# A change to a kernel

A Trainium2 kernel in Tile for eight cores. Each change is traced through the code before it is run; then its result is given, and at the end why.

## The inputs

From the reference program:

~~~python
kernel_name = 'mk_prb_d1_jaxref_r4_f7141c'
~~~

The reference program's inputs, by name, type and shape, before any split over the cores:

~~~text
L0_attn_input_tensor: bfloat16 [8, 512, 256]
L0_attn_ln_gamma: bfloat16 [256]
L0_attn_ln_beta: bfloat16 [256]
L0_attn_W_in: bfloat16 [256, 1160]
L0_attn_b_in: bfloat16 [1160]
L0_attn_A_log: bfloat16 [8]
L0_attn_D_skip: bfloat16 [8]
L0_attn_dt_bias: bfloat16 [8]
L0_attn_W_out: bfloat16 [512, 256]
L0_attn_b_out: bfloat16 [256]
L0_ffn_Wq: bfloat16 [256, 256]
L0_ffn_bq: bfloat16 [256]
L0_ffn_Wk: bfloat16 [256, 256]
L0_ffn_bk: bfloat16 [256]
L0_ffn_Wv: bfloat16 [256, 256]
L0_ffn_bv: bfloat16 [256]
L0_ffn_Wo: bfloat16 [256, 256]
L0_ffn_bo: bfloat16 [256]
L0_ffn_router_w: bfloat16 [256, 1]
L0_ffn_router_b: bfloat16 [1]
L0_ffn_W1: bfloat16 [4, 256, 1024]
L0_ffn_b1: bfloat16 [4, 1024]
L0_ffn_W2: bfloat16 [4, 1024, 256]
L0_ffn_b2: bfloat16 [4, 256]
L0_ffn_ln1_g: bfloat16 [256]
L0_ffn_ln1_b: bfloat16 [256]
L0_ffn_ln2_g: bfloat16 [256]
L0_ffn_ln2_b: bfloat16 [256]
~~~

## The kernel

This version passes the check below.

~~~python
from concourse import bass, mybir
from concourse.bass import MemoryType
BF = mybir.dt.bfloat16
F32 = mybir.dt.float32
F16 = mybir.dt.float16
I32 = mybir.dt.int32
ACT = mybir.ActivationFunctionType
OP = mybir.AluOpType
AX = mybir.AxisListType
EPS = 1e-5
def input_shard_spec():
    return {"L0_attn_input_tensor": (("core_a", "core_b", "hbm"), None, None)}
def bc(ap, dim, n):
    s = list(ap.shape)
    return ap.unsqueeze(dim).broadcast_to(s[:dim] + [n] + s[dim:])
def kernel(tc, ins, outs):
    nc = tc.nc
    V, S, T, G = nc.vector, nc.scalar, nc.tensor, nc.gpsimd
    A = {k[8:]: v for k, v in ins.items() if k.startswith("L0_attn_")}
    F = {k[7:]: v for k, v in ins.items() if k.startswith("L0_ffn_")}
    x_in = A["input_tensor"]
    import contextlib
    es = contextlib.ExitStack()
    with es:
        cst = es.enter_context(tc.tile_pool(name="cst", bufs=1))
        sm = es.enter_context(tc.tile_pool(name="sm", bufs=2))
        es_a = contextlib.ExitStack()
        pha = es_a.enter_context(tc.tile_pool(name="pha", bufs=1))
        wk = es_a.enter_context(tc.tile_pool(name="wk", bufs=2))
        def ct(shape, dt, name):
            return cst.tile(shape, dt, name=name, tag=name)
        def at(shape, dt, name):
            return pha.tile(shape, dt, name=name, tag=name)
        x_sb = ct([128, 4, 256], BF, "x_sb")
        def load_w(name, src, eng, kd, n):
            t = (at if name in ("win", "wq", "wkk", "wv", "wout") else ct)([128, kd, n], BF, name)
            eng.dma_start(out=t[:], in_=src.rearrange("(k p) n -> p k n", p=128))
            return t
        vr = ct([16, 128], BF, "vr")
        def row(r, src, n):
            nc.sync.dma_start(out=vr[r:r + n, :], in_=src.rearrange("(r c) -> r c", c=128))
        def bcast(name, src, n):
            t = ct([128, n], BF, name)
            nc.sync.dma_start(out=t[:], in_=bc(src, 0, 128))
            return t
        for tb in range(4):
            (nc.sync if tb % 2 == 0 else nc.scalar).dma_start(out=x_sb[:, tb, :], in_=x_in[0, tb * 128:(tb + 1) * 128, :])
        wq = load_w("wq", F["Wq"][:, :], nc.scalar, 2, 256)
        wkk = load_w("wkk", F["Wk"][:, :], nc.scalar, 2, 256)
        row(0, A["ln_gamma"][:], 2)
        row(2, A["ln_beta"][:], 2)
        row(6, F["bq"][:], 2)
        row(8, F["bk"][:], 2)
        row(10, F["bv"][:], 2)
        win = at([128, 2, 1160], BF, "win")
        nc.sync.dma_start(out=win[:, :, 1024:1160], in_=A["W_in"][:, 1024:1160].rearrange("(k p) n -> p k n", p=128))
        row(4, A["b_in"][1024:1152], 1)
        nc.sync.dma_start(out=vr[5:6, 0:64], in_=A["b_in"][1088:1152].unsqueeze(0))
        nc.sync.dma_start(out=vr[5:6, 64:128], in_=A["b_in"][1024:1088].unsqueeze(0))
        dtb_b = bcast("dtb_b", A["dt_bias"][:], 8)
        binc_b = bcast("binc_b", A["b_in"][1024:1160], 136)
        alog_b = bcast("alog_b", A["A_log"][:], 8)
        vr2 = ct([32, 128], BF, "vr2")
        wv = load_w("wv", F["Wv"][:, :], nc.sync, 2, 256)
        nc.sync.dma_start(out=win[:, :, 512:1024], in_=A["W_in"][:, 512:1024].rearrange("(k p) n -> p k n", p=128))
        dsk_b = bcast("dsk_b", A["D_skip"][:], 8)
        bin_b = bcast("bin_b", A["b_in"][512:1024], 512)
        brow = ct([128, 1024], BF, "brow")
        V.memset(brow[:], 0.0)
        nc.sync.dma_start(out=brow[0:1, 0:512], in_=A["b_in"][0:512].unsqueeze(0))
        nc.sync.dma_start(out=win[:, :, 0:512], in_=A["W_in"][:, 0:512].rearrange("(k p) n -> p k n", p=128))
        wo = load_w("wo", F["Wo"][:, :], nc.sync, 2, 256)
        wout = load_w("wout", A["W_out"][:, :], nc.sync, 4, 256)
        nc.sync.dma_start(out=brow[0:1, 512:768], in_=F["bo"][:].unsqueeze(0))
        nc.sync.dma_start(out=brow[0:1, 768:1024], in_=A["b_out"][:].unsqueeze(0))
        nc.sync.dma_start(out=brow[1:2, 768:1024], in_=F["ln2_b"][:].unsqueeze(0))
        g1_b = bcast("g1_b", F["ln1_g"][:], 256)
        b1l_b = bcast("b1l_b", F["ln1_b"][:], 256)
        g2_b = bcast("g2_b", F["ln2_g"][:], 256)
        rw_b = bcast("rw_b", F["router_w"].rearrange("a b -> (a b)"), 256)
        nc.sync.dma_start(out=vr2[:], in_=F["b1"].rearrange("e (r c) -> (e r) c", c=128))
        rb_b = bcast("rb_b", F["router_b"][:], 1)
        b2r = ct([128, 1024], BF, "b2r")
        V.memset(b2r[:], 0.0)
        nc.sync.dma_start(out=b2r[0:1, :], in_=F["b2"].rearrange("e n -> (e n)").unsqueeze(0))
        w1 = ct([128, 4, 2, 1024], BF, "w1")
        w2 = ct([128, 4, 8, 256], BF, "w2")
        for e in range(4):
            nc.sync.dma_start(out=w1[:, e], in_=F["W1"][e].rearrange("(k p) n -> p k n", p=128))
            nc.sync.dma_start(out=w2[:, e], in_=F["W2"][e].rearrange("(k p) n -> p k n", p=128))
        S.preload_act_table_set("natural_log_exp_and_others")
        one_bf = ct([128, 128], BF, "one_bf")
        V.memset(one_bf[:], 1.0)
        warm = ct([128, 512], BF, "warm")
        V.memset(warm[:], 1.0)
        one_h = ct([128, 128], F16, "one_h")
        V.memset(one_h[:], 1.0)
        ident = ct([128, 128], BF, "ident")
        G.affine_select(out=ident[:], in_=one_bf[:], pattern=[[-1, 128]], compare_op=OP.is_equal, fill=0.0, base=0, channel_multiplier=1)
        row0 = ct([128, 128], BF, "row0")
        G.affine_select(out=row0[:], in_=one_bf[:], pattern=[[0, 128]], compare_op=OP.is_ge, fill=0.0, base=0, channel_multiplier=-1)
        row1 = ct([128, 128], BF, "row1")
        G.affine_select(out=row1[:], in_=one_bf[:], pattern=[[0, 128]], compare_op=OP.is_ge, fill=0.0, base=1, channel_multiplier=-1)
        tri_bf = ct([128, 128], BF, "tri_bf")
        G.affine_select(out=tri_bf[:], in_=one_bf[:], pattern=[[1, 128]], compare_op=OP.is_ge, fill=0.0, base=0, channel_multiplier=-1)
        tri_h = ct([128, 128], F16, "tri_h")
        G.affine_select(out=tri_h[:], in_=one_h[:], pattern=[[1, 128]], compare_op=OP.is_ge, fill=0.0, base=0, channel_multiplier=-1)
        u_h = ct([128, 128], F16, "u_h")
        G.affine_select(out=u_h[:], in_=one_h[:], pattern=[[-1, 128]], compare_op=OP.is_gt, fill=0.0, base=0, channel_multiplier=1)
        hm = ct([128, 8], F32, "hm")
        V.memset(hm[:], 1.0)
        G.affine_select(out=hm[:], in_=hm[:], pattern=[[-16, 8]], compare_op=OP.is_ge, fill=0.0, base=0, channel_multiplier=1)
        G.affine_select(out=hm[:], in_=hm[:], pattern=[[16, 8]], compare_op=OP.is_ge, fill=0.0, base=15, channel_multiplier=-1)
        nhalf = ct([128, 8], F32, "nhalf")
        V.memset(nhalf[:], -0.5)
        def ln_stats(src, name, n):
            st = ct([128, n, 6], F32, name + "st")
            mv = ct([128, n, 2], F32, name + "mv")
            for i in range(n):
                V.bn_stats(out=st[:, i, :], in_=src(i))
            for i in range(n):
                V.bn_aggr(out=mv[:, i, :], in_=st[:, i, :])
            return mv
        psA = es_a.enter_context(tc.tile_pool(name="psA", bufs=3, space=MemoryType.PSUM))
        psS = es_a.enter_context(tc.tile_pool(name="psS", bufs=2, space=MemoryType.PSUM))
        psO = es_a.enter_context(tc.tile_pool(name="psO", bufs=1, space=MemoryType.PSUM))
        def pA(dt=F32, n=512):
            return psA.tile([128, n], dt, name="pA", tag="pA")
        wm = psS.tile([128, 4, 256], F32, name="sc", tag="sc")
        for i in range(14):
            T.matmul(wm[:, 0:2, :], lhsT=one_bf[:], rhs=warm[:], start=True, stop=True)
        mv = ln_stats(lambda i: x_sb[:, i, :], "x", 4)
        rs = ct([128, 8], F32, "rs")
        ve = ct([128, 8], F32, "ve")
        V.tensor_scalar(out=ve[:, 0:4], in0=mv[:, :, 1], scalar1=EPS, scalar2=None, op0=OP.add)
        V.scalar_tensor_tensor(out=ve[:, 4:8], in0=ve[:, 0:4], scalar=EPS, in1=mv[:, :, 1], op0=OP.mult, op1=OP.add)
        S.activation(out=ve[:], in_=ve[:], func=ACT.Ln)
        S.activation(out=rs[:], in_=ve[:], func=ACT.Exp, scale=-0.5)
        xn = ct([128, 4, 256], F32, "xn")
        xnb = at([128, 4, 256], BF, "xnb")
        nmb = at([128, 4, 256], BF, "nmb")
        for i in range(4):
            V.tensor_scalar(out=xnb[:, i, :], in0=x_sb[:, i, :], scalar1=mv[:, i, 0:1], scalar2=rs[:, i:i + 1], op0=OP.subtract, op1=OP.mult)
        xT = at([128, 2, 512], BF, "xT")
        uT = at([128, 2, 512], BF, "uT")
        for kd in range(2):
            pt = pA(BF, 1024)
            for tb in range(4):
                T.transpose(pt[:, tb * 128:(tb + 1) * 128], xnb[:, tb, kd * 128:(kd + 1) * 128], ident[:])
            S.copy(out=xT[:, kd, :], in_=pt[:, 0:512])
        vc = ct([128, 16], F32, "vc")
        pt = pA(BF, 1024)
        T.transpose(pt[:, 0:12], vr[0:12, :], ident[0:12, 0:12])
        V.tensor_copy(out=vc[:, 0:12], in_=pt[:, 0:12])
        b1c = ct([128, 32], F32, "b1c")
        def do_b1c():
            pt = pA(BF, 1024)
            T.transpose(pt[:, 0:32], vr2[:], ident[0:32, 0:32])
            V.tensor_copy(out=b1c[:], in_=pt[:, 0:32])
        bq4 = ct([128, 2], F32, "bq4")
        V.tensor_scalar(out=bq4[:], in0=vc[:, 6:8], scalar1=0.25, scalar2=None, op0=OP.mult)
        qT = at([128, 2, 512], BF, "qT")
        kT = at([128, 2, 512], BF, "kT")
        kz = at([128, 16, 512], BF, "kz")
        vaug = at([128, 4, 16, 17], BF, "vaug")
        G.memset(vaug[:], 1.0)
        def proj_fm(w, m):
            p = pA()
            for kd in range(2):
                T.matmul(p[:], lhsT=w[:, kd, m * 128:(m + 1) * 128], rhs=xT[:, kd, :], start=(kd == 0), stop=(kd == 1))
            return p
        def do_kz(h):
            V.tensor_scalar(out=kz[:, h, :], in0=kT[:, h // 8, :], scalar1=hm[:, h % 8:h % 8 + 1], scalar2=None, op0=OP.mult)
        def do_q(m):
            p = proj_fm(wq, m)
            S.activation(out=qT[:, m, :], in_=p[:], func=ACT.Identity, bias=bq4[:, m:m + 1], scale=0.25)
        def do_k(m):
            p = proj_fm(wkk, m)
            V.tensor_scalar(out=kT[:, m, :], in0=p[:], scalar1=vc[:, 8 + m:9 + m], scalar2=None, op0=OP.add)
        def do_v(kb):
            p = pA()
            for kd in range(2):
                T.matmul(p[:, 0:256], lhsT=xT[:, kd, kb * 128:(kb + 1) * 128], rhs=wv[:, kd, :], start=(kd == 0), stop=(kd == 1))
            S.copy(out=vaug[:, kb, :, 0:16], in_=p[:, 0:256].rearrange("p (h d) -> p h d", d=16))
        do_q(0)
        do_k(0)
        wmb = psO.tile([128, 2, 8, 17], F32, name="o", tag="o")
        wmf = wmb[:].rearrange("p a b c -> p (a b c)")
        for i in range(16):
            T.matmul(wmf[:, 0:256], lhsT=one_bf[:], rhs=warm[:, 0:256], start=True, stop=True)
        for h in range(3):
            do_kz(h)
        for i in range(4):
            V.tensor_scalar(out=nmb[:, i, :], in0=x_sb[:, i, :], scalar1=mv[:, i, 0:1], scalar2=rs[:, 4 + i:5 + i], op0=OP.subtract, op1=OP.mult)
        for kb in range(4):
            do_v(kb)
        for kd in range(2):
            pt = pA(BF, 1024)
            for tb in range(4):
                T.transpose(pt[:, tb * 128:(tb + 1) * 128], nmb[:, tb, kd * 128:(kd + 1) * 128], ident[:])
            S.activation(out=uT[:, kd, :], in_=pt[:, 0:512], func=ACT.Identity, scale=vc[:, kd:kd + 1], bias=vc[:, 2 + kd:3 + kd])
        btm = at([128, 4, 128], BF, "btm")
        G.memset(btm[:], 0.0)
        dtp = ct([128, 4, 8], F32, "dtp")
        dbias = ct([128, 8], F32, "dbias")
        V.tensor_tensor(out=dbias[:], in0=binc_b[:, 128:136], in1=dtb_b[:], op=OP.add)
        for tb in range(4):
            p = pA()
            for kd in range(2):
                T.matmul(p[:, 0:136], lhsT=uT[:, kd, tb * 128:(tb + 1) * 128], rhs=win[:, kd, 1024:1160], start=(kd == 0), stop=(kd == 1))
            V.tensor_tensor(out=dtp[:, tb, :], in0=p[:, 128:136], in1=dbias[:], op=OP.add)
            V.tensor_tensor(out=btm[:, tb, 0:64], in0=p[:, 0:64], in1=binc_b[:, 0:64], op=OP.add)
        aneg = ct([128, 8], F32, "aneg")
        S.activation(out=aneg[:], in_=alog_b[:], func=ACT.Exp)
        dab = ct([128, 32], F32, "dab")
        dtv = ct([128, 4, 8], F32, "dtv")
        dtf = dtp[:].rearrange("p a b -> p (a b)")
        V.scalar_tensor_tensor(out=dab[:], in0=dtf, scalar=-1.0, in1=dtf, op0=OP.mult, op1=OP.min)
        S.activation(out=dab[:], in_=dab[:], func=ACT.Exp)
        S.activation(out=dab[:], in_=dab[:], func=ACT.Ln, bias=1.0)
        V.scalar_tensor_tensor(out=dtv[:].rearrange("p a b -> p (a b)"), in0=dtf, scalar=0.0, in1=dab[:], op0=OP.max, op1=OP.add)
        dta = ct([128, 4, 8], F16, "dta")
        dtt = ct([128, 4, 8], F32, "dtt")
        V.tensor_tensor(out=dtt[:], in0=dtv[:], in1=bc(aneg[:], 1, 4), op=OP.mult)
        V.tensor_scalar(out=dta[:], in0=dtt[:], scalar1=-1.0, scalar2=-60000.0, op0=OP.mult, op1=OP.max)
        pd = pA()
        dflat = dta[:].rearrange("p a b -> p (a b)")
        T.matmul(pd[:, 0:32], lhsT=tri_h[:], rhs=dflat, start=True, stop=True)
        T.matmul(pd[:, 32:64], lhsT=u_h[:], rhs=dflat, start=True, stop=True)
        T.matmul(pd[:, 64:96], lhsT=one_h[:], rhs=dflat, start=True, stop=True)
        dec = ct([128, 3, 4, 8], F32, "dec")
        S.activation(out=dec[:].rearrange("p a b c -> p (a b c)"), in_=pd[:, 0:96], func=ACT.Exp)
        attn = ct([128, 4, 256], BF, "attn")
        aT = ct([128, 2, 512], BF, "aT")
        x1 = ct([128, 4, 256], F32, "x1")
        x1T = ct([128, 2, 512], BF, "x1T")
        keys = ct([128, 4], F32, "keys")
        msk = ct([128, 4, 4], F32, "msk")
        l1 = ct([128, 4, 2], F32, "l1")
        rs1 = ct([128, 4], F32, "rs1")
        def ln1_a(tb, ps):
            pt = ps(BF, 1024)
            for kd in range(2):
                T.transpose(pt[:, kd * 128:(kd + 1) * 128], attn[:, tb, kd * 128:(kd + 1) * 128], ident[:])
            for kd in range(2):
                V.tensor_scalar(out=aT[:, kd, tb * 128:(tb + 1) * 128], in0=pt[:, kd * 128:(kd + 1) * 128], scalar1=vc[:, 10 + kd:11 + kd], scalar2=None, op0=OP.add)
            p = ps()
            T.matmul(p[:, 0:256], lhsT=row0[:], rhs=brow[:, 512:768], start=True, stop=False)
            for kd in range(2):
                T.matmul(p[:, 0:256], lhsT=aT[:, kd, tb * 128:(tb + 1) * 128], rhs=wo[:, kd, :], start=False, stop=(kd == 1))
            V.tensor_tensor(out=x1[:, tb, :], in0=p[:, 0:256], in1=xn[:, tb, :], op=OP.add)
            st = sm.tile([128, 6], F32, name="st", tag="st")
            V.bn_stats(out=st[:], in_=x1[:, tb, :])
            V.bn_aggr(out=l1[:, tb, :], in_=st[:])
        def rstd(dst, mvs, n):
            v2 = sm.tile([128, 4], F32, name="v2", tag="v2")
            V.tensor_scalar(out=v2[:, 0:n], in0=mvs, scalar1=EPS, scalar2=None, op0=OP.add)
            G.tensor_tensor(out=dst, in0=v2[:, 0:n], in1=nhalf[:, 0:n], op=OP.pow)
        def ln1_b(tb, ps, x1b_on_act):
            V.scalar_tensor_tensor(out=x1[:, tb, :], in0=x1[:, tb, :], scalar=l1[:, tb, 0:1], in1=g1_b[:], op0=OP.subtract, op1=OP.mult)
            V.scalar_tensor_tensor(out=x1[:, tb, :], in0=x1[:, tb, :], scalar=rs1[:, tb:tb + 1], in1=b1l_b[:], op0=OP.mult, op1=OP.add)
            x1b = sm.tile([128, 256], BF, name="x1b", tag="x1b")
            if x1b_on_act:
                S.copy(out=x1b[:], in_=x1[:, tb, :])
            else:
                G.tensor_copy(out=x1b[:], in_=x1[:, tb, :])
            pt = ps(BF, 1024)
            for kd in range(2):
                T.transpose(pt[:, kd * 128:(kd + 1) * 128], x1b[:, kd * 128:(kd + 1) * 128], ident[:])
            dst = x1T[:, :, tb * 128:(tb + 1) * 128]
            src = pt[:, 0:256].rearrange("p (k t) -> p k t", k=2)
            if x1b_on_act:
                S.copy(out=dst, in_=src)
            else:
                V.tensor_copy(out=dst, in_=src)
            kj = sm.tile([128, 256], F32, name="kj", tag="kj")
            V.scalar_tensor_tensor(out=kj[:], in0=x1[:, tb, :], scalar=1.0, in1=rw_b[:], op0=OP.mult, op1=OP.mult, accum_out=keys[:, tb:tb + 1])
        def router(half):
            hs = slice(half * 2, half * 2 + 2)
            kk = sm.tile([128, 2], F32, name="kk", tag="kk")
            V.tensor_scalar(out=kk[:], in0=keys[:, hs], scalar1=rb_b[:, 0:1], scalar2=None, op0=OP.add)
            ki = sm.tile([128, 2], I32, name="ki", tag="ki")
            kf = sm.tile([128, 2], F32, name="kf", tag="kf")
            gt = sm.tile([128, 2], F32, name="gt", tag="gt")
            V.tensor_copy(out=ki[:], in_=kk[:])
            V.tensor_copy(out=kf[:], in_=ki[:])
            V.tensor_tensor(out=gt[:], in0=kf[:], in1=kk[:], op=OP.is_gt)
            V.tensor_tensor(out=ki[:], in0=kf[:], in1=gt[:], op=OP.subtract)
            V.tensor_scalar(out=ki[:], in0=ki[:], scalar1=3, scalar2=None, op0=OP.bitwise_and)
            V.tensor_copy(out=kf[:], in_=ki[:])
            for e in range(4):
                V.tensor_scalar(out=msk[:, e, hs], in0=kf[:], scalar1=float(e), scalar2=None, op0=OP.is_equal)
        fill = []
        wcb = at([128, 2, 128], BF, "wcb")
        G.tensor_copy(out=wcb[:, :, 0:64], in_=win[:, :, 1088:1152])
        G.tensor_copy(out=wcb[:, :, 64:128], in_=win[:, :, 1024:1088])
        bT = at([128, 512], BF, "bT")
        cT = at([128, 512], BF, "cT")
        G.memset(bT[64:128, :], 0.0)
        def do_bc():
            p = pA()
            for kd in range(2):
                T.matmul(p[:], lhsT=win[:, kd, 1024:1152], rhs=uT[:, kd, :], start=(kd == 0), stop=(kd == 1))
            V.tensor_scalar(out=bT[0:64, :], in0=p[0:64, :], scalar1=vc[0:64, 4:5], scalar2=None, op0=OP.add)
            p = pA()
            for kd in range(2):
                T.matmul(p[:], lhsT=wcb[:, kd, :], rhs=uT[:, kd, :], start=(kd == 0), stop=(kd == 1))
            V.tensor_scalar(out=cT[:], in0=p[:], scalar1=vc[:, 5:6], scalar2=None, op0=OP.add)
        xs = at([128, 4, 512], BF, "xs")
        sz = at([128, 4, 512], BF, "sz")
        dtx = at([128, 4, 512], BF, "dtx")
        dtxe = at([128, 4, 512], BF, "dtxe")
        xd = at([128, 4, 512], BF, "xd")
        ded = ct([128, 4, 8], F32, "ded")
        def hv(ap):
            return ap.rearrange("p (h d) -> p h d", d=64)
        def do_xs(tb):
            if tb == 0:
                V.tensor_tensor(out=ded[:], in0=dec[:, 1], in1=dtv[:], op=OP.mult)
            p = pA()
            for kd in range(2):
                T.matmul(p[:], lhsT=uT[:, kd, tb * 128:(tb + 1) * 128], rhs=win[:, kd, 512:1024], start=(kd == 0), stop=(kd == 1))
            V.tensor_tensor(out=xs[:, tb, :], in0=p[:], in1=bin_b[:], op=OP.add)
            G.tensor_tensor(out=hv(dtx[:, tb, :]), in0=hv(xs[:, tb, :]), in1=bc(dtv[:, tb, :], 2, 64), op=OP.mult)
            G.tensor_tensor(out=hv(dtxe[:, tb, :]), in0=hv(xs[:, tb, :]), in1=bc(ded[:, tb, :], 2, 64), op=OP.mult)
            G.tensor_tensor(out=hv(xd[:, tb, :]), in0=hv(xs[:, tb, :]), in1=bc(dsk_b[:], 2, 64), op=OP.mult)
        def do_z(tb):
            p = pA()
            T.matmul(p[:], lhsT=row0[:], rhs=brow[:, 0:512], start=True, stop=False)
            for kd in range(2):
                T.matmul(p[:], lhsT=uT[:, kd, tb * 128:(tb + 1) * 128], rhs=win[:, kd, 0:512], start=False, stop=(kd == 1))
            th = wk.tile([128, 512], BF, name="th", tag="th")
            S.activation(out=th[:], in_=p[:], func=ACT.Tanh, scale=0.5)
            V.scalar_tensor_tensor(out=sz[:, tb, :], in0=th[:], scalar=1.0, in1=p[:], op0=OP.add, op1=OP.mult)
        yT = at([128, 4, 512], BF, "yT")
        ss = {"bf": None, "f": None}
        drs = {}
        def do_dr(c):
            drs[c] = wk.tile([128, 8, 128], F16, name="dr", tag="dr")
            G.tensor_tensor(out=drs[c][:], in0=bc(tri_h[:], 1, 8), in1=bc(dta[:, c, :], 2, 128), op=OP.mult)
        gms = {}
        Ls = {}
        Ms = {}
        ys = {}
        def do_gm(c):
            cs = slice(c * 128, (c + 1) * 128)
            pg = pA()
            T.matmul(pg[:, 0:128], lhsT=bT[:, cs], rhs=cT[:, cs], start=True, stop=True)
            gms[c] = wk.tile([128, 128], BF, name="gm", tag="gm")
            V.tensor_tensor(out=gms[c][:], in0=pg[:, 0:128], in1=tri_bf[:], op=OP.mult)
        def do_L(c, hh):
            if hh == 0:
                Ls[c] = wk.tile([128, 8, 128], BF, name="L", tag="L")
                Ms[c] = wk.tile([128, 8, 128], BF, name="M", tag="M")
            L, M = Ls[c], Ms[c]
            pl = pA()
            T.matmul(pl[:], lhsT=u_h[:], rhs=drs[c][:, hh * 4:hh * 4 + 4, :].rearrange("p a b -> p (a b)"), start=True, stop=True)
            S.activation(out=L[:, hh * 4:hh * 4 + 4, :].rearrange("p a b -> p (a b)"), in_=pl[:], func=ACT.Exp)
            V.tensor_tensor(out=M[:, hh * 4:hh * 4 + 4, :], in0=L[:, hh * 4:hh * 4 + 4, :], in1=bc(gms[c][:], 1, 4), op=OP.mult)
        def do_y(c):
            py = pA()
            for h in range(8):
                T.matmul(py[:, h * 64:(h + 1) * 64], lhsT=Ms[c][:, h, :], rhs=dtx[:, c, h * 64:(h + 1) * 64], start=True, stop=True)
            ys[c] = wk.tile([128, 512], BF, name="y", tag="y")
            V.tensor_tensor(out=ys[c][:], in0=py[:], in1=xd[:, c, :], op=OP.add)
        def do_inter(c):
            y = ys[c]
            if c > 0:
                pi = pA()
                T.matmul(pi[:], lhsT=cT[:, c * 128:(c + 1) * 128], rhs=ss["bf"][:], start=True, stop=True)
                yi = wk.tile([128, 512], BF, name="yi", tag="yi")
                V.tensor_tensor(out=hv(yi[:]), in0=hv(pi[:]), in1=bc(dec[:, 0, c, :], 2, 64), op=OP.mult)
                V.tensor_tensor(out=y[:], in0=y[:], in1=yi[:], op=OP.add)
            V.tensor_tensor(out=y[:], in0=y[:], in1=sz[:, c, :], op=OP.mult)
        def do_yT(c):
            pt = pA(BF, 1024)
            for j in range(4):
                T.transpose(pt[:, j * 128:(j + 1) * 128], ys[c][:, j * 128:(j + 1) * 128], ident[:])
            V.tensor_scalar(out=yT[:, :, c * 128:(c + 1) * 128], in0=pt[:, 0:512].rearrange("p (j t) -> p j t", j=4), scalar1=0.5, scalar2=None, op0=OP.mult)
        def do_state(c):
            ps = pA()
            T.matmul(ps[:], lhsT=btm[:, c, :], rhs=dtxe[:, c, :], start=True, stop=True)
            nf = wk.tile([128, 512], F32, name="st_f", tag="st_f")
            nb = wk.tile([128, 512], BF, name="st_bf", tag="st_bf")
            if ss["f"] is None:
                V.tensor_copy(out=nf[:], in_=ps[:])
            else:
                tmp = wk.tile([128, 512], F32, name="sttmp", tag="sttmp")
                G.tensor_tensor(out=hv(tmp[:]), in0=hv(ss["f"][:]), in1=bc(dec[:, 2, c, :], 2, 64), op=OP.mult)
                V.tensor_tensor(out=nf[:], in0=tmp[:], in1=ps[:], op=OP.add)
            G.tensor_copy(out=nb[:], in_=nf[:])
            ss["f"], ss["bf"] = nf, nb
        base = ct([128, 4, 256], F32, "base")
        xx = at([128, 4, 256], F32, "xx")
        def do_xn(i):
            G.tensor_scalar(out=xn[:, i, :], in0=x_sb[:, i, :], scalar1=mv[:, i, 0:1], scalar2=rs[:, i:i + 1], op0=OP.subtract, op1=OP.mult)
        def do_xx(i):
            G.tensor_tensor(out=xx[:, i, :], in0=x_sb[:, i, :], in1=xn[:, i, :], op=OP.add)
        def do_base(tb):
            p = pA()
            T.matmul(p[:, 0:256], lhsT=row1[:], rhs=brow[:, 768:1024], start=True, stop=False)
            for j in range(4):
                T.matmul(p[:, 0:256], lhsT=yT[:, j, tb * 128:(tb + 1) * 128], rhs=wout[:, j, :], start=False, stop=(j == 3))
            V.tensor_tensor(out=base[:, tb, :], in0=p[:, 0:256], in1=xx[:, tb, :], op=OP.add)
        f = fill.append
        f(lambda: (do_q(1), do_k(1), do_dr(0)))
        f(lambda: do_bc())
        def chunk_steps(c):
            return [
                lambda: do_xs(c),
                lambda: do_gm(c),
                lambda: (do_z(c), do_xn(c)),
                lambda: do_L(c, 0),
                lambda: (do_L(c, 1), do_dr(c + 1) if c < 3 else None),
                lambda: do_y(c),
                lambda: do_inter(c),
                lambda: (do_yT(c), do_xx(c)),
            ] + ([lambda: do_state(c)] if c < 3 else []) + [lambda: do_base(c)]
        for c in range(4):
            fill += chunk_steps(c)
        late = [
            lambda: ln1_a(0, pA),
            lambda: (ln1_a(1, pA), rstd(rs1[:, 0:2], l1[:, 0:2, 1], 2)),
            lambda: ln1_b(0, pA, False),
            lambda: ln1_b(1, pA, False),
            lambda: (router(0), do_b1c()),
        ]
        pos = 30
        for k, st in enumerate(late):
            fill.insert(pos + 2 * k, st)
        o_sb = ct([128, 4, 16], F32, "o_rz")
        ptp = es_a.enter_context(tc.tile_pool(name="ptp", bufs=4))
        nfill = len(fill)
        done = 0
        prev = None
        def do_pv(half, h, o, pt):
            g = h // 8
            for q in range(2):
                for kb in range(4):
                    T.matmul(o[:, q, h % 8, :], lhsT=pt[:, kb, q * 128:(q + 1) * 128], rhs=vaug[:, kb, h, :], start=(kb == 0), stop=(kb == 3))
            if h % 8 == 7:
                qs = slice(half * 2, half * 2 + 2)
                V.reciprocal(out=o_sb[:, qs, g * 8:g * 8 + 8], in_=o[:, :, :, 16])
                if half == 1 and g == 1:
                    check_z()
                V.tensor_tensor(out=attn[:, qs, g * 128:(g + 1) * 128].rearrange("p q (h d) -> p q h d", d=16), in0=o[:, :, :, 0:16], in1=bc(o_sb[:, qs, g * 8:g * 8 + 8], 3, 16), op=OP.mult)
        lim = ct([128, 2], F32, "lim")
        bad = ct([128, 1], F32, "bad")
        badb = ct([128, 1], BF, "badb")
        def check_z():
            z = o_sb[:].rearrange("p a b -> p (a b)")
            V.tensor_reduce(out=lim[:, 0:1], in_=z, axis=AX.X, op=OP.max)
            V.tensor_reduce(out=lim[:, 1:2], in_=z, axis=AX.X, op=OP.min)
            V.tensor_scalar(out=bad[:], in0=lim[:, 1:2], scalar1=1e-30, scalar2=None, op0=OP.is_lt)
            V.scalar_tensor_tensor(out=badb[:], in0=lim[:, 0:1], scalar=1e20, in1=bad[:], op0=OP.is_gt, op1=OP.add)
        for half in range(2):
            for h in range(16):
                if h % 8 == 0:
                    o = psO.tile([128, 2, 8, 17], F32, name="o", tag="o")
                if half == 0 and h + 3 < 16:
                    do_kz(h + 3)
                sc = psS.tile([128, 4, 256], F32, name="sc", tag="sc")
                for kb in range(4):
                    T.matmul(sc[:, kb, :], lhsT=kz[:, h, kb * 128:(kb + 1) * 128], rhs=qT[:, h // 8, half * 256:(half + 1) * 256], start=True, stop=True)
                pt = ptp.tile([128, 4, 256], BF, name="pt", tag="pt")
                S.activation(out=pt[:], in_=sc[:], func=ACT.Exp)
                ci = half * 16 + h
                do_pv(half, h, o, pt)
                want = min(nfill, ((ci + 1) * nfill + 30) // 31)
                if half == 0:
                    want = min(want, 28)
                while done < want:
                    fill[done]()
                    done += 1
        while done < nfill:
            fill[done]()
            done += 1
        pz = pA()
        T.matmul(pz[0:1, 0:1], lhsT=one_bf[:, 0:1], rhs=badb[:], start=True, stop=True)
        bint = ct([1, 1], I32, "bint")
        V.tensor_copy(out=bint[:], in_=pz[0:1, 0:1])
        rv = nc.values_load(bint[0:1, 0:1], min_val=0, max_val=256)
        with tc.If(rv > 0, preferred_fallthrough_block=False):
            with tc.For_i(0, 8, 1) as h8:
                for m in range(2):
                    hd = h8 + m * 8
                    of = psO.tile([128, 2, 8, 17], F32, name="o", tag="o")
                    for qb in range(4):
                        sc = psS.tile([128, 4, 256], F32, name="sc", tag="sc")
                        sf = sc[:].rearrange("p a b -> p (a b)")
                        T.matmul(sf[:, 0:512], lhsT=qT[:, m, qb * 128:(qb + 1) * 128], rhs=kz[:, bass.ds(hd, 1), :].rearrange("p a b -> p (a b)"), start=True, stop=True)
                        nm = ptp.tile([128, 1], F32, name="nm", tag="nm")
                        V.tensor_reduce(out=nm[:], in_=sf[:, 0:512], axis=AX.X, op=OP.max, negate=True)
                        pt = ptp.tile([128, 4, 256], BF, name="pt", tag="pt")
                        pf = pt[:].rearrange("p a b -> p (a b)")
                        S.activation(out=pf[:, 0:512], in_=sf[:, 0:512], func=ACT.Exp, bias=nm[:, 0:1])
                        tp = pA(BF, 1024)
                        for kb in range(4):
                            T.transpose(tp[:, kb * 128:(kb + 1) * 128], pf[:, kb * 128:(kb + 1) * 128], ident[:])
                        V.tensor_copy(out=pf[:, 512:1024], in_=tp[:, 0:512])
                        for kb in range(4):
                            T.matmul(of[:, 0, qb, :], lhsT=pf[:, 512 + kb * 128:512 + (kb + 1) * 128], rhs=vaug[:, kb, bass.ds(hd, 1), :].rearrange("p a b -> p (a b)"), start=(kb == 0), stop=(kb == 3))
                    rz = ptp.tile([128, 4], F32, name="rz", tag="rz")
                    V.reciprocal(out=rz[:], in_=of[:, 0, 0:4, 16])
                    V.tensor_tensor(out=attn[:, :, bass.ds(hd * 16, 16)], in0=of[:, 0, 0:4, 0:16], in1=bc(rz[:], 2, 16), op=OP.mult)
            for tb in range(2):
                ln1_a(tb, pA)
            rstd(rs1[:, 0:2], l1[:, 0:2, 1], 2)
            for tb in range(2):
                ln1_b(tb, pA, False)
            router(0)
        es_a.close()
        psB = es.enter_context(tc.tile_pool(name="psB", bufs=4, space=MemoryType.PSUM))
        psW = es.enter_context(tc.tile_pool(name="psW", bufs=3, space=MemoryType.PSUM))
        hp = es.enter_context(tc.tile_pool(name="hp", bufs=2))
        def pB(dt=F32, n=512):
            return psB.tile([128, n], dt, name="pB", tag="pB")
        for tb in (2, 3):
            ln1_a(tb, pB)
        rstd(rs1[:, 2:4], l1[:, 2:4, 1], 2)
        for tb in (2, 3):
            ln1_b(tb, pB, True)
        router(1)
        mine = ct([128, 4, 256], BF, "mine")
        l2 = ct([128, 4, 2], F32, "l2")
        rs2 = ct([128, 4], F32, "rs2")
        def ffn(half):
            hs = slice(half * 256, half * 256 + 256)
            for e in range(4):
                hT = hp.tile([128, 8, 256], BF, name="hT", tag="hT")
                for f2 in range(4):
                    p = pB()
                    for i in range(2):
                        f = f2 * 2 + i
                        for kd in range(2):
                            T.matmul(p[:, i * 256:(i + 1) * 256], lhsT=w1[:, e, kd, f * 128:(f + 1) * 128], rhs=x1T[:, kd, hs], start=(kd == 0), stop=(kd == 1))
                    for i in range(2):
                        f = f2 * 2 + i
                        col = b1c[:, e * 8 + f:e * 8 + f + 1]
                        if f2 % 2 == 0 or e == 1:
                            S.activation(out=hT[:, f, :], in_=p[:, i * 256:(i + 1) * 256], func=ACT.Relu, bias=col)
                        else:
                            V.tensor_scalar(out=hT[:, f, :], in0=p[:, i * 256:(i + 1) * 256], scalar1=col, scalar2=0.0, op0=OP.add, op1=OP.max)
                for q in range(2):
                    tb = half * 2 + q
                    p = psW.tile([128, 256], F32, name="pW", tag="pW")
                    T.matmul(p[:], lhsT=row0[:], rhs=b2r[:, e * 256:(e + 1) * 256], start=True, stop=False)
                    for f in range(8):
                        T.matmul(p[:], lhsT=hT[:, f, q * 128:(q + 1) * 128], rhs=w2[:, e, f, :], start=False, stop=(f == 7))
                    V.scalar_tensor_tensor(out=x1[:, tb, :], in0=p[:], scalar=msk[:, e, tb:tb + 1], in1=x1[:, tb, :], op0=OP.mult, op1=OP.add)
        def ln2(tb):
            st = sm.tile([128, 6], F32, name="st", tag="st")
            V.bn_stats(out=st[:], in_=x1[:, tb, :])
            V.bn_aggr(out=l2[:, tb, :], in_=st[:])
            rstd(rs2[:, tb:tb + 1], l2[:, tb, 1:2], 1)
            V.scalar_tensor_tensor(out=x1[:, tb, :], in0=x1[:, tb, :], scalar=l2[:, tb, 0:1], in1=g2_b[:], op0=OP.subtract, op1=OP.mult)
            V.scalar_tensor_tensor(out=mine[:, tb, :], in0=x1[:, tb, :], scalar=rs2[:, tb:tb + 1], in1=base[:, tb, :], op0=OP.mult, op1=OP.add)
        ffn(0)
        ln2(0)
        ln2(1)
        ffn(1)
        ln2(2)
        ln2(3)
        every = ct([128, 8, 4, 256], BF, "every")
        ev = every[:].rearrange("p r t d -> p r (t d)")
        with tc.collective(replica_groups=[list(range(8))], shared_outs=[ev], sems=1) as cc:
            (recv,) = cc.sems
            inc = cc.remote_dma_broadcast_einops(ev, mine[:].rearrange("p t d -> p (t d)"), remote_sem=recv, repeat="R p f -> S p R f")
            cc.wait_inc(recv, inc, acquire=[ev])
        for r in range(8):
            nc.sync.dma_start(out=outs[0][r].rearrange("(t p) d -> p t d", p=128), in_=every[:, r])
~~~

## The check

Each version is built for the chip and then run in the instruction-level simulator with its race detector on. The run must end, and the outputs must be finite and agree with the reference within bounds. A version can fail by a data race, a semaphore race, a deadlock, NaN or inf, wrong values, a read of memory that it has not written, or a refusal by the build. The simulator fills memory that was never written with NaN and refuses most reads of bytes that still belong to an earlier tile. Tile gives a tile its slot at its first write; tiles of one tag take their slots in the order in which the code first writes them, while other ready work may be reordered; a deadlock over slots is found when the kernel is built. The race detector takes semaphore waits and drains, with what follows from them, as order. Queue order serves between TensorE's matmuls and transposes, except in the row-tile case below; on another engine it does not order a compute instruction's write after an earlier compute instruction's read, whatever the distance. It also counts as data races, when nothing orders them, two engines on one PSUM bank and 32-partition quadrant, reads included; two matmuls from different row tiles of one tiling mode into one bank and quadrant; and two Pool instructions in which different Q7 cores both read or both write the same 16 partitions, the cores being counted from each operand's start partition. A wait on an engine's compute instruction covers its earlier compute instructions. Most reads of SBUF or PSUM bytes last written under another tensor's name are refused, padding included.

## Change 1, to the kernel above

~~~diff
--- before.py
+++ after.py
@@ -1,5 +1,7 @@
 from concourse import bass, mybir
 from concourse.bass import MemoryType
+from concourse.libnrt import PhysicalAddress, physical_to_logical_core_id
+from concourse.replica_groups import get_dma_mask_from_physical
 BF = mybir.dt.bfloat16
 F32 = mybir.dt.float32
 F16 = mybir.dt.float16
@@ -13,12 +15,19 @@
 def bc(ap, dim, n):
     s = list(ap.shape)
     return ap.unsqueeze(dim).broadcast_to(s[:dim] + [n] + s[dim:])
+def to_rank0(arm):
+    rank = arm.logical % 8
+    chip = arm.pa.phys - arm.pa.phys % 8
+    (dst,) = [c for c in range(chip, chip + 8) if physical_to_logical_core_id(c, arm.node_id_4) == arm.logical - rank]
+    pa = PhysicalAddress.from_phys(dst, node_id=arm.node_id_4)
+    return rank, pa, (0xFFFF if rank == 0 else get_dma_mask_from_physical(arm.pa.phys, dst))
 def kernel(tc, ins, outs):
     nc = tc.nc
     V, S, T, G = nc.vector, nc.scalar, nc.tensor, nc.gpsimd
     A = {k[8:]: v for k, v in ins.items() if k.startswith("L0_attn_")}
     F = {k[7:]: v for k, v in ins.items() if k.startswith("L0_ffn_")}
     x_in = A["input_tensor"]
+    pid = nc.sync.partition_id()
     import contextlib
     es = contextlib.ExitStack()
     with es:
@@ -515,39 +524,34 @@
         hp = es.enter_context(tc.tile_pool(name="hp", bufs=2))
         def pB(dt=F32, n=512):
             return psB.tile([128, n], dt, name="pB", tag="pB")
-        for tb in (2, 3):
-            ln1_a(tb, pB)
-        rstd(rs1[:, 2:4], l1[:, 2:4, 1], 2)
-        for tb in (2, 3):
-            ln1_b(tb, pB, True)
-        router(1)
         mine = ct([128, 4, 256], BF, "mine")
         l2 = ct([128, 4, 2], F32, "l2")
         rs2 = ct([128, 4], F32, "rs2")
-        def ffn(half):
+        def ffn(half, e):
             hs = slice(half * 256, half * 256 + 256)
-            for e in range(4):
-                hT = hp.tile([128, 8, 256], BF, name="hT", tag="hT")
-                for f2 in range(4):
-                    p = pB()
-                    for i in range(2):
-                        f = f2 * 2 + i
-                        for kd in range(2):
-                            T.matmul(p[:, i * 256:(i + 1) * 256], lhsT=w1[:, e, kd, f * 128:(f + 1) * 128], rhs=x1T[:, kd, hs], start=(kd == 0), stop=(kd == 1))
-                    for i in range(2):
-                        f = f2 * 2 + i
-                        col = b1c[:, e * 8 + f:e * 8 + f + 1]
-                        if f2 % 2 == 0 or e == 1:
-                            S.activation(out=hT[:, f, :], in_=p[:, i * 256:(i + 1) * 256], func=ACT.Relu, bias=col)
-                        else:
-                            V.tensor_scalar(out=hT[:, f, :], in0=p[:, i * 256:(i + 1) * 256], scalar1=col, scalar2=0.0, op0=OP.add, op1=OP.max)
-                for q in range(2):
-                    tb = half * 2 + q
-                    p = psW.tile([128, 256], F32, name="pW", tag="pW")
-                    T.matmul(p[:], lhsT=row0[:], rhs=b2r[:, e * 256:(e + 1) * 256], start=True, stop=False)
-                    for f in range(8):
-                        T.matmul(p[:], lhsT=hT[:, f, q * 128:(q + 1) * 128], rhs=w2[:, e, f, :], start=False, stop=(f == 7))
-                    V.scalar_tensor_tensor(out=x1[:, tb, :], in0=p[:], scalar=msk[:, e, tb:tb + 1], in1=x1[:, tb, :], op0=OP.mult, op1=OP.add)
+            hT = hp.tile([128, 8, 256], BF, name="hT", tag="hT")
+            for f2 in range(4):
+                p = pB()
+                for i in range(2):
+                    f = f2 * 2 + i
+                    for kd in range(2):
+                        T.matmul(p[:, i * 256:(i + 1) * 256], lhsT=w1[:, e, kd, f * 128:(f + 1) * 128], rhs=x1T[:, kd, hs], start=(kd == 0), stop=(kd == 1))
+                for i in range(2):
+                    f = f2 * 2 + i
+                    col = b1c[:, e * 8 + f:e * 8 + f + 1]
+                    if i == 0 or (half == 0 and e == 0):
+                        S.activation(out=hT[:, f, :], in_=p[:, i * 256:(i + 1) * 256], func=ACT.Relu, bias=col)
+                    else:
+                        V.tensor_scalar(out=hT[:, f, :], in0=p[:, i * 256:(i + 1) * 256], scalar1=col, scalar2=0.0, op0=OP.add, op1=OP.max)
+            for q in range(2):
+                tb = half * 2 + q
+                p = psW.tile([128, 256], F32, name="pW", tag="pW")
+                T.matmul(p[:], lhsT=row0[:], rhs=b2r[:, e * 256:(e + 1) * 256], start=True, stop=False)
+                for f in range(8):
+                    T.matmul(p[:], lhsT=hT[:, f, q * 128:(q + 1) * 128], rhs=w2[:, e, f, :], start=False, stop=(f == 7))
+                V.scalar_tensor_tensor(out=x1[:, tb, :], in0=p[:], scalar=msk[:, e, tb:tb + 1], in1=x1[:, tb, :], op0=OP.mult, op1=OP.add)
+        every = ct([128, 4, 8, 256], BF, "every")
+        cc = es.enter_context(tc.collective(replica_groups=[list(range(8))], shared_outs=[every[:]], sems=4))
         def ln2(tb):
             st = sm.tile([128, 6], F32, name="st", tag="st")
             V.bn_stats(out=st[:], in_=x1[:, tb, :])
@@ -555,17 +559,27 @@
             rstd(rs2[:, tb:tb + 1], l2[:, tb, 1:2], 1)
             V.scalar_tensor_tensor(out=x1[:, tb, :], in0=x1[:, tb, :], scalar=l2[:, tb, 0:1], in1=g2_b[:], op0=OP.subtract, op1=OP.mult)
             V.scalar_tensor_tensor(out=mine[:, tb, :], in0=x1[:, tb, :], scalar=rs2[:, tb:tb + 1], in1=base[:, tb, :], op0=OP.mult, op1=OP.add)
-        ffn(0)
+            for arm in tc.SwitchCoreId([mybir.EngineType.Pool]):
+                rank, pa, mask = to_rank0(arm)
+                cc.remote_dma(every[:, tb, rank, :], mine[:, tb, :], remote_sem=cc.sems[tb], pid=pa.pnc, routing_id=pa.rid, dma_engine_mask=mask)
+                if rank:
+                    for _ in range(6):
+                        cc.remote_sem_update(cc.sems[tb], pid=arm.pa.pnc, routing_id=arm.pa.rid, dma_engine_mask=0xFFFF)
+            cc.wait_inc(cc.sems[tb], 96, acquire=[every[:, tb]])
+            with tc.If(pid == 0):
+                nc.sync.dma_start(out=outs[0][:, tb * 128:(tb + 1) * 128, :].rearrange("r p d -> p r d"), in_=every[:, tb])
+        for tb in (2, 3):
+            ln1_a(tb, pB)
+        rstd(rs1[:, 2:4], l1[:, 2:4, 1], 2)
+        ffn(0, 0)
+        for tb in (2, 3):
+            ln1_b(tb, pB, True)
+        router(1)
+        for e in range(1, 4):
+            ffn(0, e)
         ln2(0)
         ln2(1)
-        ffn(1)
+        for e in range(4):
+            ffn(1, e)
         ln2(2)
         ln2(3)
-        every = ct([128, 8, 4, 256], BF, "every")
-        ev = every[:].rearrange("p r t d -> p r (t d)")
-        with tc.collective(replica_groups=[list(range(8))], shared_outs=[ev], sems=1) as cc:
-            (recv,) = cc.sems
-            inc = cc.remote_dma_broadcast_einops(ev, mine[:].rearrange("p t d -> p (t d)"), remote_sem=recv, repeat="R p f -> S p R f")
-            cc.wait_inc(recv, inc, acquire=[ev])
-        for r in range(8):
-            nc.sync.dma_start(out=outs[0][r].rearrange("(t p) d -> p t d", p=128), in_=every[:, r])
~~~

### Trace

1. Hunks in order.
 - Imports: `PhysicalAddress`, `physical_to_logical_core_id`, `get_dma_mask_from_physical`.
 - `to_rank0(arm)`: returns the rank, the address of the chip's rank 0 and an engine mask.
 - `pid = nc.sync.partition_id()`: a core number on the SP engine.
 - The ln1 block for tb 2, 3 and `router(1)` move below the new function definitions.
 - `ffn(half)` becomes `ffn(half, e)`. The ACT/DVE split goes from `f2 % 2 == 0 or e == 1` to `i == 0 or (half == 0 and e == 0)`. This touches tags pB and hT.
 - `every` changes from [128, 8, 4, 256] to [128, 4, 8, 256]. The collective is opened on `es` with four semaphores.
 - `ln2(tb)` gains a send to rank 0, a wait for 96, and a store under `tc.If(pid == 0)`.
 - The final order interleaves `ffn(0, 0)` with ln1 of tb 2 and 3. The broadcast, its wait and the eight stores on every core are removed.

2. Space. `every` was 8*4*256*2 = 16384 bytes per partition and is now 4*8*256*2 = 16384, in the same pool. PSUM after `es_a.close()` is psB 4 banks plus psW 3 (256 fp32 padded to one bank), 7 of 8 as before. No growth.

3. Does `ffn(0, 0)` read anything not yet written, now that it precedes `ln1_b(2)` and `router(1)`? It reads `x1T[:, kd, 0:256]`, written by `ln1_b(0)` and `ln1_b(1)` in the fill list. It reads `msk[:, 0, 0:1]` and `msk[:, 0, 1:2]`, written by `router(0)`, and `b1c` from `do_b1c()`. It updates `x1[:, 0]` and `x1[:, 1]`. All of these precede it. `ln1_b(2)` and `ln1_b(3)` write `x1T[..., 256:512]`, first read by `ffn(1, 0)`, and `router(1)` writes `msk[:, e, 2:4]`, first read there too. Every expert still runs once per half. Closed.

4. Slots. The pB first writes are: `ln1_a(2)` two, `ln1_a(3)` two, `ffn(0, 0)` four, `ln1_b` two, then four per expert. The fifth pB tile reuses the first slot, which is freed once `aT` is written. None of the ffn tiles waits on a later ln1_b tile: `ffn(0, 0)` needs only tb 0 and 1 data. The `ln1_b` tiles wait for ffn tiles whose readers write hT. hT has two slots, and `ffn(0, 0)` and `ffn(0, 1)` take them without needing a release; the third waits for the psW matmuls of the first. psW tiles are freed by the x1 update, which needs only msk and x1. No cycle.

5. Does the new split put ACT and DVE on one PSUM bank at once? For half 0, e 1, f2 0, ACT reads `p[:, 0:256]` and DVE reads `p[:, 256:512]` of a [128, 512] fp32 tile. That is one 2 KiB bank and all four quadrants. The Trainium skill's PSUM page says even read against read collides there, whatever the columns. In the old split both i of one f2 went to one engine, so this pairing is new. Tile tracks dependencies at bank level and serializes any same-bank pair of two engines within one tensor, and p is one tile. The two readers therefore get a semaphore between them. The cost is time only.

6. Arithmetic of the split: both arms compute relu(p + col), with `col` at `e * 8 + f`, and hT columns f are disjoint. The two accumulation groups in one bank run one after the other, group 0 complete before `start` of group 1, so clearing the bits cannot hurt group 0's finished data. The matmul loop did not change. Closed.

7. Send shapes. `every[:, tb, rank, :]` is [128, 256] and `mine[:, tb, :]` is [128, 256], both BF. For rank 5, tb 2, the destination is element offset 2*2048 + 5*256 = 5376 on rank 0. Eight ranks and four tb tile `every` without overlap. `mine[:, tb]` is written by the last `V.scalar_tensor_tensor` of `ln2(tb)` and never again, so a later `ln2` cannot overwrite an unsent block.

8. Store. `outs[0][:, tb * 128:(tb + 1) * 128, :].rearrange("r p d -> p r d")` is [128, 8, 256], matching `every[:, tb]`. The old store put `every[p, r, t, d]` at row t*128 + p of `outs[0][r]`, the same place. Four tb cover 512 rows.

9. Semaphore counts on ranks 1 to 7. The wait is 96 and the only local arrivals are six `remote_sem_update` calls with mask 0xFFFF. At 16 each, one per engine, that is 6*16 = 96. Each tb has its own semaphore, so one wait cannot be met by another tb's increments.

10. Semaphore count on rank 0. Its own DMA has mask 0xFFFF, so 16. Seven peers must give 80. If every peer mask had 16 engines the total would be 16 + 112 = 128 and the wait at 96 would pass early. If each had 8, it would be 16 + 56 = 72 and it would hang. A split of three peers at 16 and four at 8 gives 48 + 32 = 80, exactly 96. The big-picture page of the Trainium skill puts two dies on a chip, hence three peers on rank 0's die and four across, which fits that split. The body of `get_dma_mask_from_physical` is not printed, so its masks stay unknown. The number 96 equals neither 8*16 nor a uniform mask, which is consistent with the two-die reading.

11. Acquire and lifetime. `acquire=[every[:, tb]]` precedes the DMA that reads `every[:, tb]`; later arrivals go to another tb's bytes. `every` is in cst, which outlives the collective: `es` closes in reverse and the collective was entered after cst, psB and hp. The collective opens before the first send, and its readiness does not depend on any peer's ffn. No wait cycle is visible.

12. Control flow. `tc.SwitchCoreId([mybir.EngineType.Pool])` contains only remote operations. `tc.If(pid == 0)` contains only an SP DMA, and `pid` was read on SP, so the value is on the engine that uses it. How the builder lowers an If on an SP-only value is not shown. The send reads SBUF only and no DMA touches PSUM. There is no crossbar transpose DMA in the kernel, so remote writes have no such partner.

13. Outputs on other cores. Only partition 0 writes `outs[0]`; formerly every core wrote all eight blocks. If the check reads another core's copy, it finds unwritten memory. `input_shard_spec` covers only an input, and the output's reading core is not printed. The whole result exists on core 0.

14. Weighing. Reordering, slots, PSUM sharing and shapes close on printed lines. At least two places rest on unseen lines: the mask sum on rank 0, where a mismatch would hang or race, and the output read only from core 0. The riskiest new access is the store's read of `every[:, tb]` on rank 0, covered by `cc.wait_inc(cc.sems[tb], 96, acquire=[every[:, tb]])` if the masks sum to 96, as the die split suggests. The forecast is a pass, with moderate doubt.

Verdict before the run: it passes the check (chance of passing: 69 in 100).

### Result

The version passed the check.

## Why change 1 passed

A near version deadlocked:

~~~text
concourse.bass_interp.DeadlockException: Deadlock detected!
 Core 1 deadlocked waiting for Sem97 (barrier_Pool_Activation_PE_DVE_SP_release), sem=0 is_ge 1 in instruction I-8738
 Core 1 deadlocked waiting for Sem97 (barrier_Pool_Activation_PE_DVE_SP_release), sem=0 is_ge 1 in instruction I-8740
~~~

From that version to this one:

~~~diff
--- before.py
+++ after.py
@@ -563,4 +563,7 @@
                 rank, pa, mask = to_rank0(arm)
                 cc.remote_dma(every[:, tb, rank, :], mine[:, tb, :], remote_sem=cc.sems[tb], pid=pa.pnc, routing_id=pa.rid, dma_engine_mask=mask)
+                if rank:
+                    for _ in range(6):
+                        cc.remote_sem_update(cc.sems[tb], pid=arm.pa.pnc, routing_id=arm.pa.rid, dma_engine_mask=0xFFFF)
             cc.wait_inc(cc.sems[tb], 96, acquire=[every[:, tb]])
             with tc.If(pid == 0):
~~~

The fragile place is the announcement `cc.wait_inc(cc.sems[tb], 96, acquire=[every[:, tb]])`, which all eight cores make, although every `cc.remote_dma` aims at rank 0. From the tools' source: the call itself executes nothing and only orders later uses of `every[:, tb]`, yet every announced count is waited for at the kernel's end.

On ranks 1 to 7 the store under `tc.If(pid == 0)` is not executed, so no data there needs the count, but it must still arrive. Six `cc.remote_sem_update` calls addressed to `arm.pa`, the core itself, with mask 0xFFFF supply 6 × 16 = 96 on each `cc.sems[tb]`. Rank 0 skips them under `if rank:`; its own send gives 16 and seven peers must give 80.

The near version lacks only those lines. Core 1 then receives nothing on the four semaphores while 96 is announced on each. The message shows core 1 stuck at Sem97, a barrier release, with value 0. It does not name the missing count; likely an engine waiting for 96 never reached that barrier. Core 0 is not among the printed lines.

The deciding rule is the final wait, from the tools' source; the arithmetic is from the code. The pass settles nothing about a chip run, which was not run.

The trace in hindsight. The forecast was right. Step 9 decided it: six updates of 16 meet 96 on ranks 1 to 7. It did not state that the count is awaited at the kernel's end even where nothing reads `every`.

Step 13 is false in "Only partition 0 writes `outs[0]`": core 0 writes it, from all 128 partitions.

Step 10 rested on the unprinted `get_dma_mask_from_physical`; 16 + 3 × 16 + 4 × 8 = 96 is a guess that the pass agrees with, though the individual masks stay unseen. Step 12 left the lowering of the If open, and step 13 which core's output is read; the pass settles both for this simulator check.

To carry over. When a broadcast becomes a send to one core but every core still announces the same `wait_inc` count, add up the increments that reach each core, non-receivers included, since the count is awaited at the kernel's end even if no instruction there reads the buffer.
